# A change to a kernel

A Trainium2 kernel in raw Bass. Each change is traced through the code before it is run; then its result is given, and at the end why.

## The inputs

From the reference program:

~~~python
kernel_name = 'mk_adj_resnorm_d2_adj_512_d1fbb5'
_drawn_inputs = setup_inputs
def setup_inputs(seed: int = 0):
    np.random.seed(seed)
    _w = jnp.asarray
    def _rec_inputs():
        import jax
        import jax.numpy as jnp
        _gk = jax.random.key(seed)
        x = -0.0005207 + 1.001 * jax.random.normal(jax.random.fold_in(_gk, 1), (16, 1024, 512), jnp.float32)
        _a = jax.random.bernoulli(jax.random.fold_in(_gk, 2), 0.015625, (16, 1024, 1024))
        adj = _a.astype(jnp.int32)
        return x, adj
    x, adj = _rec_inputs()
    def _L0_gnn_setup():
        import jax, jax.numpy as jnp
        import numpy as np
        NEG_INF = -1e+30
        NEG_SLOPE = 0.2
        key = jax.random.key(seed)
        k1, k2, k3, k4, k5 = jax.random.split(key, 5)
        B, N, D, H = (2, 2048, 512, 8)
        k = D // H
        return {'x': jax.random.normal(k1, (B, N, D), dtype=jnp.float32), 'A': jax.random.randint(k2, (B, N, N), 0, 2, dtype=jnp.int32), 'W_proj': jax.random.normal(k3, (D, D), dtype=jnp.float32) * (1.0 / np.sqrt(D)), 'W_att': jax.random.normal(k4, (H, 2 * k), dtype=jnp.float32) * (1.0 / np.sqrt(2 * k)), 'b_att': jax.random.normal(k5, (H,), dtype=jnp.float32) * 0.01}
    _L0_gnn_all = _L0_gnn_setup()
    _L0_gnn_in = {k: v for k, v in _L0_gnn_all.items() if k in ('W_proj', 'W_att', 'b_att', )}
    del _L0_gnn_all
    def _L1_gnn_setup():
        import jax, jax.numpy as jnp
        import numpy as np
        NEG_INF = -9000000000000000.0
        ALPHA = 0.2
        key = jax.random.key(seed)
        k1, k2, k3, k4, k5 = jax.random.split(key, 5)
        B, N, F_in, F_out, H = (4, 2048, 512, 64, 8)
        x = jax.random.normal(k1, (B, N, F_in), dtype=jnp.float32)
        adj = jax.random.randint(k2, (B, N, N), 0, 2, dtype=jnp.int32)
        W = jax.random.normal(k3, (H, F_in, F_out), dtype=jnp.float32) * (1.0 / np.sqrt(F_in))
        a1 = jax.random.normal(k4, (H, F_out), dtype=jnp.float32) * (1.0 / np.sqrt(2 * F_out))
        a2 = jax.random.normal(k5, (H, F_out), dtype=jnp.float32) * (1.0 / np.sqrt(2 * F_out))
        return {'x': x, 'adj': adj, 'W': W, 'a1': a1, 'a2': a2}
    _L1_gnn_all = _L1_gnn_setup()
    _L1_gnn_in = {k: v for k, v in _L1_gnn_all.items() if k in ('W', 'a1', 'a2', )}
    del _L1_gnn_all
    return {
        "x": x,
        "adj": adj,
        "L0_gnn_W_proj": _L0_gnn_in["W_proj"],
        "L0_gnn_W_att": _L0_gnn_in["W_att"],
        "L0_gnn_b_att": _L0_gnn_in["b_att"],
        "L1_gnn_W": _L1_gnn_in["W"],
        "L1_gnn_a1": _L1_gnn_in["a1"],
        "L1_gnn_a2": _L1_gnn_in["a2"],
    }
def setup_inputs(seed=0):
    import zlib
    import numpy as np
    out = dict(_drawn_inputs(seed))
    spreads = {}
    factors = {'L0_gnn_b_att': 64.0}
    for name, (base, spread) in spreads.items():
        noise = np.random.default_rng([zlib.crc32(name.encode()), seed]).standard_normal(out[name].shape)
        drawn = base * np.exp(spread * noise) if base else spread * noise
        out[name] = jnp.asarray(drawn.astype(out[name].dtype))
    for name, factor in factors.items():
        out[name] = (out[name] * factor).astype(out[name].dtype)
    return out
~~~

## The kernel

This version passes the check below. Parts that the changes do not touch are left out, as marked.

~~~python
import numpy as np
import concourse.bass as bass
from concourse import mybir
from contextlib import ExitStack
fp32 = mybir.dt.float32
bf16 = mybir.dt.bfloat16
fp8 = mybir.dt.float8e4
int32 = mybir.dt.int32
ALU = mybir.AluOpType
ACT = mybir.ActivationFunctionType
AX = mybir.AxisListType
P = 128
B, N, D = 16, 1024, 512
H, K = 8, 64
T = N // P
F = D // P
KD = K + 1
PARTS = 3
W3 = PARTS * KD
UNITS = 2 * B
SLOPE = 0.2
EPS = 1e-5
EDGE = 2.0 ** -6
SIGN_TO_EDGE = 4
CHUNK = 2
NCHUNK = T // CHUNK
PAIR = 2
PAIRS = T // PAIR
ACCS = 4
assert H * K == D
def gat_two_layers(nc, x, adj, W0, att0, b0, W1, a1, a2, ident_in, select_in, out):
    ctx = ExitStack()
    with ctx:
        def sb(name, shape, dt):
            return ctx.enter_context(nc.sbuf_tensor(name, shape, dt))
        def pb(name, shape, dt):
            return ctx.enter_context(nc.psum_tensor(name, shape, dt))
        def sem(name):
            return ctx.enter_context(nc.semaphore(name))
        ident = sb("ident", [P, P], fp32)
        ident_b = sb("ident_b", [P, P], bf16)
        ones = sb("ones", [P, P], fp32)
        select = sb("select", [P, H, P], bf16)
        weight = [sb(f"weight{l}", [P, F, D], fp32) for l in range(2)]
        score_w = [sb(f"score_w{l}", [P, F, 2 * H], fp32) for l in range(2)]
        score_b = sb("score_b", [P, 2, 2 * H], fp32)
        half_neg = sb("half_neg", [P, PAIR], fp32)
        xs = [sb(f"xs{p}", [P, T, D], fp32) for p in range(2)]
        mask = [sb(f"mask{p}", [P, T, N], fp8) for p in range(2)]
        adj_rows = sb("adj_rows", [P, 2, N], bf16)
        xT = sb("xT", [P, 2, F, P], fp32)
        h_ones = [sb(f"h_ones{q}", [P, T, H, KD], fp32) for q in range(2)]
        sd = [sb(f"sd{q}", [P, T, 2 * H], fp32) for q in range(2)]
        sT = [sb(f"sT{q}", [P, N], bf16) for q in range(2)]
        s_parts = sb("s_parts", [P, T, P], bf16)
# ... lines 56 to 68 left out
        y_parts = [sb(f"y_parts{k}", [P, 2, T, PARTS, KD], bf16) for k in range(2)]
        sums = [sb(f"sums{k}", [P, T, 2, KD], fp32) for k in range(2)]
        den = [sb(f"den{k}", [P, 3, T], fp32) for k in range(2)]
        o = sb("o", [P, T, D], fp32)
        stats = sb("stats", [P, T, 6], fp32)
        mv = sb("mv", [P, T, 2], fp32)
        rstd = sb("rstd", [P, T], fp32)
        shift = sb("shift", [P, T], fp32)
        staged = sb("staged", [P, 2, 2, D], fp32)
        s_ps = pb("s_ps", [P, N], fp32)
        acc = [pb(f"acc{k}", [P, 512], fp32) for k in range(ACCS)]
        misc = pb("misc", [P, 512], fp32)
        misc_b = misc[:, :].bitcast(bf16).rearrange("p (t n) -> p t n", t=T)
        wide = pb("wide", [P, 512], fp32)
        const_in = sem("const_in")
        w_in = sem("w_in")
        att_in = sem("att_in")
        x_in = [[sem(f"x_in{p}{k}") for k in range(PAIRS)] for p in range(2)]
        adj_in = [sem(f"adj_in{k}") for k in range(2)]
        out_stored = [sem(f"out_stored{k}") for k in range(2)]
        setup_dve = sem("setup_dve")
# ... lines 90 to 92 left out
        attended = sem("attended")
        xT_ps = sem("xT_ps")
        h_ps = sem("h_ps")
        sd_ps = sem("sd_ps")
        mask_ps = sem("mask_ps")
        guard_ps = sem("guard_ps")
        sT_ps = sem("sT_ps")
        mean_ps = sem("mean_ps")
        signed = sem("signed")
        xT_copied = sem("xT_copied")
        h_copied = sem("h_copied")
        exps = sem("exps")
        mean_copied = sem("mean_copied")
        rounded = sem("rounded")
# ... lines 107 to 109 left out
        edges = sem("edges")
        rest = sem("rest")
        middle = sem("middle")
        sd_copied = sem("sd_copied")
        mask_copied = sem("mask_copied")
        guard = sem("guard")
        sT_made = sem("sT_made")
        sT_copied = sem("sT_copied")
        dens = sem("dens")
        residual = sem("residual")
# ... lines 120 to 122 left out
        combined = sem("combined")
        summed = sem("summed")
        rstds = sem("rstds")
        GUARD = 6
        def wait(eng, s, value):
            if not isinstance(value, int) or value > 0:
                eng.wait_ge(s, value)
        def stand_apart(eng):
            eng.sem_inc(passed, 1)
        def phases(eng, phase):
            phase(-1, 3)
            phase(0, 0)
            loops = B // 2 - 1
            with eng.Fori(0, loops) as i:
                for phi in (1, 2, 3):
                    phase(i, phi)
                phase(i + 1, 0)
            for phi in (1, 2, 3):
                phase(loops, phi)
            phase(loops + 1, 0)
        def parts_of(pair, phi):
            if not isinstance(pair, int):
                return True, True, True
            u = 4 * pair + phi
            return 0 <= u < UNITS, u + 1 < UNITS, u - 1 >= 0
        def next_phase(pair, phi):
            return (pair, phi + 1) if phi < 3 else (pair + 1, 0)
        def prev_phase(pair, phi):
            return (pair, phi - 1) if phi > 0 else (pair - 1, 3)
# ... lines 152 to 155 left out
        MASK_AT = [(0, 3), (2, 2), (3, 2), (3, 7), (4, 3), (4, 7), (5, 5), (6, 7)]
        TURN_AT = [(2, 5), (3, 0), (3, 3), (3, 6), (4, 1), (4, 4), (5, 0), (5, 3)]
        PROJECT_AT = [(2, 7), (3, 2), (3, 5), (3, 7), (4, 3), (4, 6), (5, 2), (5, 5)]
        def job(places, h, it):
            return places.index((h, it)) if (h, it) in places else None
        def heads_ahead(pair, phi, h):
            attn, prep, _ = parts_of(pair, phi)
            if h < H - 1:
                return (pair, phi, h + 1) if attn else None
            return (*next_phase(pair, phi), 0) if prep else None
        def head_behind(pair, phi, h):
            attn, _, ends = parts_of(pair, phi)
            if h > 0:
                return (pair, phi, h - 1) if attn else None
            return (*prev_phase(pair, phi), H - 1) if ends else None
        def unit(pair, phi):
            return 4 * pair + phi
        block = ctx.enter_context(nc.Block())
        @block.sync
        def _(sp):
            sp.dma_start(ident[:, :], ident_in).then_inc(const_in, 16)
            sp.dma_start(select[:, :, :].bitcast(mybir.dt.uint16), select_in).then_inc(const_in, 16)
            sp.dma_start(weight[0][:, :, :], W0.rearrange("(k p) o -> p k o", p=P)).then_inc(w_in, 16)
            for k in range(F):
                sp.dma_start(weight[1][:, k, :].rearrange("p (h o) -> p h o", h=H),
                             W1[:, k * P:(k + 1) * P, :].rearrange("h p o -> p h o")).then_inc(w_in, 16)
            for n, v in enumerate((att0[:, 0:K], att0[:, K:2 * K], a1, a2)):
                sp.dma_start(o[:, n, :].rearrange("p (h o) -> p h o", h=H),
                             v.rearrange("(a h) o -> a h o", a=1).to_broadcast([P, H, K])).then_inc(att_in, 16)
            sp.dma_start(score_b[:, 0, 0:H], b0.rearrange("(a h) -> a h", a=1).to_broadcast([P, H]))\
              .then_inc(att_in, 16)
            def load_x(g, p, k):
                tiles = slice(k * PAIR, (k + 1) * PAIR)
                src = x[bass.ds(g, 1)].rearrange("a (t p) d -> p (a t) d", p=P)
                sp.dma_start(xs[p][:, tiles, :], src[:, tiles, :]).then_inc(x_in[p][k], 16)
            for k in range(PAIRS):
                load_x(0, 0, k)
            def phase(pair, phi):
                attn, prep, ends = parts_of(pair, phi)
                done = T * unit(*prev_phase(pair, phi))
                g = graph_of(*prev_phase(pair, phi))
                final = ends and phi in (0, 3)
                for k in range(PAIRS):
                    if final:
                        wait(sp, applied, done + 2 * (k + 1))
                        dst = out[bass.ds(g, 1)].rearrange("a (t p) d -> p (a t) d", p=P)
                        sp.dma_start(dst[:, 2 * k:2 * k + 2, :], staged[:, k % 2, :, :])\
                          .then_inc(out_stored[k % 2], 16)
                    if prep and attn and phi in (0, 3):
                        load_x(mask_graph(pair, phi), (phi + 1) % 2, k)
# ... lines 206 to 209 left out
        def _(pool):
# ... lines 211 to 219 left out
            def scale_head(pair, phi, h):
                u, q = unit(pair, phi), phi % 2
                g = H * u + h
                if h == 0:
                    pool.wait_ge(exps, u + 1)
                    pool.wait_ge(h_copied, T * (u + 1))
                for k in range(2):
                    wait(pool, rest, 3 * g - 1 + k)
                    factor = uvpq[q][:, 2 + k, :, h:h + 1].to_broadcast([P, T, KD])
                    nc.gpsimd.tensor_tensor(y[:, k], h_ones[q][:, :, h, :], factor, ALU.mult).then_inc(scaled, 1)
            def rest_of_v(pair, phi, h):
                g = H * unit(pair, phi) + h
                pool.wait_ge(rounded, 2 * g + 1)
                nc.gpsimd.tensor_tensor(y[:, 0], y[:, 0], y_parts[h % 2][:, 0, :, 0, :], ALU.subtract)\
                  .then_inc(rest_v, 1)
            def combine_sums(pair, phi, h):
                u, q = unit(pair, phi), phi % 2
                g = H * u + h
                s = sums[h % 2]
                pool.wait_ge(acc_read, T * (g + 1))
                for k in range(2):
                    factor = uvpq[q][:, k, :, h:h + 1].to_broadcast([P, T, KD])
                    nc.gpsimd.tensor_tensor(s[:, :, k, :], s[:, :, k, :], factor, ALU.mult).then_inc(combined, 1)
                pool.wait_ge(combined, 6 * g + 2)
                nc.gpsimd.tensor_tensor(s[:, :, 0, :], s[:, :, 0, :], s[:, :, 1, :], ALU.add).then_inc(combined, 1)
            def divide_sums(pair, phi, h):
                u, q = unit(pair, phi), phi % 2
                g = H * u + h
                s, r = sums[h % 2], den[h % 2]
                o_h, fill = o[:, :, h * K:(h + 1) * K], s[:, :, 1, 0:K]
                pool.wait_ge(dens, 3 * g + 3)
                if h == 0:
                    wait(pool, residual, T * u)
                    pool.wait_ge(mean_copied, u + 1)
                nc.gpsimd.tensor_tensor(fill, r[:, 0:1, :].rearrange("p a t -> p t a").to_broadcast([P, T, K]),
                                        h_mean[q][:, h:h + 1, :].to_broadcast([P, T, K]), ALU.mult)\
# ... lines 256 to 261 left out
            def rstd_pair(pair, phi, k):
                n = PAIRS * unit(pair, phi) + k
                tiles = slice(k * PAIR, (k + 1) * PAIR)
                pool.wait_ge(normed, 2 * PAIR * (n + 1))
                stand_apart(pool)
                nc.gpsimd.tensor_scalar(rstd[:, tiles], mv[:, tiles, 1], EPS, None, ALU.add).then_inc(rstds, 1)
                nc.gpsimd.tensor_scalar(shift[:, tiles], mv[:, tiles, 0], -1.0, None, ALU.mult).then_inc(rstds, 1)
                pool.wait_ge(rstds, 4 * n + 1)
                nc.gpsimd.tensor_tensor(rstd[:, tiles], rstd[:, tiles], half_neg[:, :], ALU.pow).then_inc(rstds, 1)
                pool.wait_ge(rstds, 4 * n + 3)
                nc.gpsimd.tensor_tensor(shift[:, tiles], shift[:, tiles], rstd[:, tiles], ALU.mult).then_inc(rstds, 1)
# ... lines 273 to 284 left out
            def phase(pair, phi):
                attn, prep, ends = parts_of(pair, phi)
                if phi == 1 and not (isinstance(pair, int) and pair == B // 2 - 1):
                    pool.wait_ge(mask_ps, T * (2 * pair + 2))
                    for it in range(2):
                        load_adj(2 * pair + 2, it)
                for h in range(H):
                    ahead, behind = heads_ahead(pair, phi, h), head_behind(pair, phi, h)
                    norm = prev_phase(pair, phi) if ends and h in (2, 3) else None
                    if ahead:
                        scale_head(*ahead)
                    if norm and h == 2:
                        rstd_pair(*norm, 0)
                    if behind:
                        combine_sums(*behind)
                    if ahead:
                        rest_of_v(*ahead)
                    if norm and h == 3:
                        rstd_pair(*norm, 2)
                    if behind:
                        divide_sums(*behind)
                    if norm:
                        rstd_pair(*norm, 1 if h == 2 else 3)
                    for it in range(T):
                        if prep and job(PROJECT_AT, h, it) is not None:
                            sum_tile(*next_phase(pair, phi), job(PROJECT_AT, h, it))
                        t = job(MASK_AT, h, it)
                        if prep and phi in (0, 3) and t is not None and (t < T - 2 or phi == 3):
                            g = mask_graph(pair, phi)
                            pool.wait_ge(mask_ps, T * g + t + 1)
                            load_adj(g if t < T - 2 else g + 1, (t + 2) % T)
            phases(pool, phase)
        @block.scalar
        def _(act):
            def sign_tile(pair, phi, h, t):
                u, q = unit(pair, phi), phi % 2
                g = H * u + h
                if t == 0:
                    act.wait_ge(s_rows, g + 1)
                    act.wait_ge(sd_copied, T * (u + 1))
                    wait(act, attended, T * (g - 1))
                    stand_apart(act)
                nc.scalar.activation(neg[h % 2][:, t, :], s_ps[:, :], ACT.Sign,
# ... lines 328 to 332 left out
            def copy_xT(pair, phi, t):
                n = T * unit(pair, phi) + t
                act.wait_ge(xT_ps, n + 1)
                wait(act, sd_ps, n - 1)
                nc.scalar.activation(xT[:, t % 2], misc[:, :].rearrange("p (k n) -> p k n", k=F), ACT.Copy)\
                  .then_inc(xT_copied, 1)
            def copy_h(pair, phi, t):
                act.wait_ge(h_ps, T * unit(pair, phi) + t + 1)
                nc.scalar.activation(h_ones[phi % 2][:, t, :, 0:K], wide[:, :].rearrange("p (h o) -> p h o", h=H),
                                     ACT.Copy).then_inc(h_copied, 1)
            def apply_tile(pair, phi, t):
                u, p = unit(pair, phi), phi % 2
                k = t // PAIR
# ... lines 346 to 351 left out
                  .then_inc(applied, 1)
            SIGNS = {0: (0, 1), 1: (2,), 2: (3,), 3: (4,), 4: (5,), 5: (6,), 6: (7,)}
            HIGH = {1: 0, 2: 1}
            APPLY = {(2, 3): 0, (3, 0): 1, (3, 5): 2, (4, 0): 3}
            def phase(pair, phi):
                _, prep, ends = parts_of(pair, phi)
                nxt = next_phase(pair, phi)
                for h in range(H):
                    ahead = heads_ahead(pair, phi, h)
                    for it in range(T):
                        if h == 6 and it == 5 and prep:
                            act.wait_ge(guard, GUARD * (unit(*nxt) + 1))
                            nc.scalar.activation(uvpq[nxt[1] % 2][:, :, :, :], args[:, :, :, :], ACT.Exp)\
                              .then_inc(exps, 1)
                        if ahead:
                            for t in SIGNS.get(it, ()):
                                sign_tile(*ahead, t)
                            if it in HIGH:
                                high_part(*ahead, HIGH[it])
                        if ends and (h, it) in APPLY:
                            for k in range(PAIR):
                                apply_tile(*prev_phase(pair, phi), PAIR * APPLY[h, it] + k)
                        if prep and job(TURN_AT, h, it) is not None:
                            copy_xT(*nxt, job(TURN_AT, h, it))
                        if prep and job(PROJECT_AT, h, it) is not None:
                            copy_h(*nxt, job(PROJECT_AT, h, it))
                    if h == 7 and prep:
                        act.wait_ge(mean_ps, unit(*nxt) + 1)
                        nc.scalar.activation(h_mean[nxt[1] % 2][:, :, :],
                                             wide[:, :].rearrange("p (h o) -> p h o", h=H), ACT.Copy,
                                             scale=1.0 / N).then_inc(mean_copied, 1)
# ... lines 383 to 385 left out
        def _(dve):
            chain = [0]
            def link(ins):
                chain[0] += 1
                ins.then_inc(setup_dve, 1)
                dve.wait_ge(setup_dve, chain[0])
# ... lines 392 to 394 left out
            nc.vector.memset(d_max[:, :], 0.0)
            nc.vector.memset(s_parts[:, :, :], 0.0)
            link(nc.vector.memset(score_b[:, 1, :], 0.0))
            link(nc.vector.memset(score_b[:, 0, H:2 * H], 0.0))
            dve.wait_ge(const_in, 32)
            link(nc.vector.tensor_copy(ident_b[:, :], ident[:, :]))
            dve.wait_ge(w_in, 16 * (1 + F))
            dve.wait_ge(att_in, 16 * 5)
            for l in range(2):
                for n in range(2):
                    vec = o[:, 2 * l + n, :].rearrange("p (a c) -> p a c", a=1).to_broadcast([P, F, D])
                    tmp = o[:, 4:4 + F, :]
                    link(nc.vector.tensor_tensor(tmp, weight[l][:, :, :], vec, ALU.mult))
                    link(nc.vector.tensor_reduce(score_w[l][:, :, n * H:(n + 1) * H],
                                                 tmp.rearrange("p k (h o) -> p k h o", h=H), AX.X, ALU.add))
            def read_acc(pair, phi, h, it):
                g = H * unit(pair, phi) + h
                dve.wait_ge(attended, T * g + it + 1)
                if it == 0:
                    wait(dve, combined, 6 * (g - 1))
                nc.vector.tensor_reduce(sums[h % 2][:, it],
                                        acc[it % ACCS][:, 0:2 * W3].rearrange("p (k s c) -> p k c s", k=2, s=PARTS),
                                        AX.X, ALU.add).then_inc(acc_read, 1)
# ... lines 418 to 445 left out
            def denominators(pair, phi, h):
                g = H * unit(pair, phi) + h
                s, r = sums[h % 2], den[h % 2]
                dve.wait_ge(combined, 6 * g + 3)
                nc.vector.tensor_scalar(r[:, 0, :], s[:, :, 0, K], 0.0, None, ALU.is_equal).then_inc(dens, 1)
                dve.wait_ge(dens, 3 * g + 1)
                nc.vector.tensor_tensor(r[:, 1, :], s[:, :, 0, K], r[:, 0, :], ALU.add).then_inc(dens, 1)
                dve.wait_ge(dens, 3 * g + 2)
                nc.vector.reciprocal(r[:, 2, :], r[:, 1, :]).then_inc(dens, 1)
            def add_residual(pair, phi, t):
                u, p = unit(pair, phi), phi % 2
                if t == 0:
                    dve.wait_ge(combined, 6 * H * (u + 1))
                if phi < 2:
                    nc.vector.scalar_tensor_tensor(xs[p][:, t, :], o[:, t, :], 0.0, xs[p][:, t, :], ALU.max, ALU.add)\
                      .then_inc(residual, 1)
                else:
                    nc.vector.tensor_tensor(xs[p][:, t, :], o[:, t, :], xs[p][:, t, :], ALU.add).then_inc(residual, 1)
            def norm_tile(pair, phi, t):
                n = T * unit(pair, phi) + t
                dve.wait_ge(residual, n + 1)
                nc.vector.bn_stats(stats[:, t, :], xs[phi % 2][:, t, :]).then_inc(normed, 1)
                dve.wait_ge(normed, 2 * n + 1)
                stand_apart(dve)
                nc.vector.bn_aggr(mv[:, t, :], stats[:, t, :]).then_inc(normed, 1)
            def copy_sd(pair, phi, t):
                u = unit(pair, phi)
                dve.wait_ge(sd_ps, T * u + t + 1)
                nc.vector.tensor_tensor(sd[phi % 2][:, t, :], misc[:, 0:2 * H], score_b[:, phi // 2, :], ALU.add)\
                  .then_inc(sd_copied, 1)
            def copy_mask(g, p, it):
                dve.wait_ge(mask_ps, T * g + it + 1)
                stand_apart(dve)
                nc.vector.tensor_scalar(mask[p][:, :, it * P:(it + 1) * P], misc_b, 0.0, EDGE, ALU.is_gt, ALU.mult, saturate=False)\
                  .then_inc(mask_copied, 1)
            def guard_a(pair, phi):
                u, q = unit(pair, phi), phi % 2
                s, d = sd[q][:, :, 0:H], sd[q][:, :, H:2 * H]
                dve.wait_ge(sd_copied, T * (u + 1))
                nc.vector.tensor_reduce(d_max[:, 0:H], d.rearrange("p t h -> p h t"), AX.X, ALU.max)\
                  .then_inc(guard, 1)
                nc.vector.tensor_copy(s_parts[:, :, 0:H], s).then_inc(sT_made, 1)
                dve.wait_ge(sT_made, 4 * u + 1)
                nc.vector.tensor_tensor(s_rest[:, :, :], s, s_parts[:, :, 0:H], ALU.subtract).then_inc(sT_made, 1)
                dve.wait_ge(sT_made, 4 * u + 2)
# ... lines 491 to 516 left out
                nc.vector.tensor_copy(sT[phi % 2][:, :].rearrange("p (t n) -> p t n", t=T), misc_b)\
                  .then_inc(sT_copied, 1)
            EDGES = {1: 0, 3: 1, 5: 2, 7: 3}
            NORM = {(2, 0): 0, (2, 4): 1, (3, 1): 2, (3, 5): 3}
            def phase(pair, phi):
                attn, prep, ends = parts_of(pair, phi)
                nxt, prv = next_phase(pair, phi), prev_phase(pair, phi)
                for h in range(H):
                    ahead, behind = heads_ahead(pair, phi, h), head_behind(pair, phi, h)
                    for it in range(T):
                        if behind and it == 4:
                            denominators(*behind)
                        if ahead and it == 4:
                            rest_of_q(*ahead)
                            middle_part(*ahead, 1)
                        if ahead and it == 5:
                            middle_part(*ahead, 0)
                            low_part(*ahead, 0)
                        if ahead and it == 6:
                            low_part(*ahead, 1)
                        if ahead and it in EDGES:
                            make_edges(*ahead, EDGES[it])
                        if attn:
                            read_acc(pair, phi, h, it)
                        if ends and h == 1 and it < PAIRS:
                            for k in range(PAIR):
                                add_residual(*prv, PAIR * it + k)
                        if ends and (h, it) in NORM:
                            for k in range(PAIR):
                                norm_tile(*prv, PAIR * NORM[h, it] + k)
                        if prep and job(PROJECT_AT, h, it) is not None:
                            copy_sd(*nxt, job(PROJECT_AT, h, it))
                        if prep and phi in (0, 3) and job(MASK_AT, h, it) is not None:
                            copy_mask(mask_graph(pair, phi), (phi + 1) % 2, job(MASK_AT, h, it))
                        if prep and (h, it) == (5, 7):
                            guard_a(*nxt)
                        if prep and h == 6:
                            if it == 1:
                                guard_b(*nxt)
                            if it == 3:
                                guard_c(*nxt)
                            if it == 5:
                                copy_sT(*nxt)
            phases(dve, phase)
        @block.tensor
        def _(pe):
            def rows_of_s(pair, phi, h):
                u, q = unit(pair, phi), phi % 2
                g = H * u + h
                if h == 0:
                    pe.wait_ge(sT_copied, u + 1)
                wait(pe, signed, T * g)
                for k in range(2):
                    last = nc.tensor.matmul(s_ps[:, k * 512:(k + 1) * 512], select[:, h, :],
                                            sT[q][:, k * 512:(k + 1) * 512], start=True, stop=True)
# ... lines 572 to 604 left out
            def project(pair, phi, t):
                u, l = unit(pair, phi), phi // 2
                n = T * u + t
                pe.wait_ge(xT_copied, n + 1)
                if t == 0:
                    wait(pe, mean_copied, u)
                else:
                    pe.wait_ge(h_copied, n)
                for k in range(F):
                    last = nc.tensor.matmul(wide[:, :], xT[:, t % 2, k, :], weight[l][:, k, :],
                                            start=(k == 0), stop=(k == F - 1))
                last.then_inc(h_ps, 1)
                for k in range(F):
                    last = nc.tensor.matmul(misc[:, 0:2 * H], xT[:, t % 2, k, :], score_w[l][:, k, :],
                                            start=(k == 0), stop=(k == F - 1))
                last.then_inc(sd_ps, 1)
            def phase(pair, phi):
                attn, prep, ends = parts_of(pair, phi)
                nxt = next_phase(pair, phi)
                u = unit(*nxt)
                empty = (mask_copied, T * (2 * pair + 1 + phi)) if phi < 2 else (sT_copied, u)
                for h in range(H):
                    ahead = heads_ahead(pair, phi, h)
                    for it in range(T):
                        if ahead and (h, it) == (H - 1, 0):
                            rows_of_s(*ahead)
                        if it == T - 1 and h != H - 2:
                            after = (pair, phi, h + 2) if h < H - 2 else (*nxt, 1)
                            if (attn if h < H - 2 else prep):
                                rows_of_s(*after)
                        if attn:
                            attend(pair, phi, h, it)
                        if not prep:
                            continue
                        if job(TURN_AT, h, it) is not None:
                            wait(pe, *empty)
                            transpose_x(*nxt, job(TURN_AT, h, it))
                        if job(PROJECT_AT, h, it) is not None:
                            t = job(PROJECT_AT, h, it)
                            project(*nxt, t)
                            empty = (sd_copied, T * u + t + 1)
                        if h == 6 and it == 0:
                            wait(pe, *empty)
                            pe.wait_ge(guard, GUARD * u + 1)
                            nc.tensor.transpose(misc[:, 0:P], d_max[:, :], ident[:, :]).then_inc(guard_ps, 1)
                        if h == 6 and it == 2:
                            pe.wait_ge(guard, GUARD * u + 3)
                            nc.tensor.matmul(misc[:, 0:H], ones[:, :], d_diag[:, :], start=True, stop=True)\
                              .then_inc(guard_ps, 1)
                        if h == 6 and it == 4:
                            pe.wait_ge(guard, GUARD * u + 4)
                            pe.wait_ge(sT_made, 4 * (u + 1))
                            for t in range(T):
                                last = nc.tensor.transpose(misc_b[:, t, :], s_parts[:, t, :], ident_b[:, :])
                            last.then_inc(sT_ps, 1)
                            empty = (sT_copied, u + 1)
                        if phi in (0, 3) and job(MASK_AT, h, it) is not None:
                            g, t = mask_graph(pair, phi), job(MASK_AT, h, it)
                            wait(pe, *empty)
                            transpose_mask(g, t)
                            empty = (mask_copied, T * g + t + 1)
                        if h == 7 and it == 3:
                            pe.wait_ge(summed, (T - 1) * (u + 1))
                            pe.wait_ge(h_copied, T * (u + 1))
                            nc.tensor.matmul(wide[:, :], ones[:, :], h_sum[:, :], start=True, stop=True)\
                              .then_inc(mean_ps, 1)
            pe.wait_ge(setup_dve, 3 + 8)
            phases(pe, phase)
def kernel(x, adj, L0_gnn_W_proj, L0_gnn_W_att, L0_gnn_b_att, L1_gnn_W, L1_gnn_a1, L1_gnn_a2):
    import concourse.bacc as bacc
    from concourse.bass_utils import run_bass_kernel_spmd
    nc = bacc.Bacc("TRN2", target_bir_lowering=False, num_devices=1)
    select = np.zeros((P, H, P), np.uint16)
# ... lines 678 to 686 left out
    aps = [nc.dram_tensor(f"in_{n}", a.shape, mybir.dt.from_np(a.dtype), kind="ExternalInput").ap()
           for n, a in ins.items()]
    out = nc.dram_tensor("out_x", (B, N, D), fp32, kind="ExternalOutput").ap()
# ... lines 690 to 693 left out
~~~

## The check

Each version is built for the chip and then run in the instruction-level simulator with its race detector on. The run must end, and the outputs must be finite and agree with the reference within bounds. A version can fail by a data race, a semaphore race, a deadlock, NaN or inf, wrong values, a read of memory that it has not written, or a refusal by the build. The simulator fills memory that was never written with NaN and refuses most reads of bytes that still belong to an earlier tile.

## Change 1, to the kernel above

~~~diff
--- before.py
+++ after.py
@@ -26,6 +26,7 @@
 NCHUNK = T // CHUNK
 PAIR = 2
 PAIRS = T // PAIR
+HALF = D // 2
 ACCS = 4
 assert H * K == D
 def gat_two_layers(nc, x, adj, W0, att0, b0, W1, a1, a2, ident_in, select_in, out):
@@ -41,9 +42,10 @@
         ident_b = sb("ident_b", [P, P], bf16)
         ones = sb("ones", [P, P], fp32)
         select = sb("select", [P, H, P], bf16)
-        weight = [sb(f"weight{l}", [P, F, D], fp32) for l in range(2)]
-        score_w = [sb(f"score_w{l}", [P, F, 2 * H], fp32) for l in range(2)]
-        score_b = sb("score_b", [P, 2, 2 * H], fp32)
+        weight = [sb(f"weight{l}", [P, F, D + 2 * H], fp32) for l in range(2)]
+        score_w = [w[:, :, HALF:HALF + 2 * H] for w in weight]
+        att_vec = sb("att_vec", [P, 4, D], fp32)
+        score_b = sb("score_b", [P, 2, H], fp32)
         half_neg = sb("half_neg", [P, PAIR], fp32)
         xs = [sb(f"xs{p}", [P, T, D], fp32) for p in range(2)]
         mask = [sb(f"mask{p}", [P, T, N], fp8) for p in range(2)]
@@ -69,7 +71,7 @@
         y_parts = [sb(f"y_parts{k}", [P, 2, T, PARTS, KD], bf16) for k in range(2)]
         sums = [sb(f"sums{k}", [P, T, 2, KD], fp32) for k in range(2)]
         den = [sb(f"den{k}", [P, 3, T], fp32) for k in range(2)]
-        o = sb("o", [P, T, D], fp32)
+        o = [sb(f"o{k}", [P, T, K], fp32) for k in range(2)]
         stats = sb("stats", [P, T, 6], fp32)
         mv = sb("mv", [P, T, 2], fp32)
         rstd = sb("rstd", [P, T], fp32)
@@ -80,9 +82,9 @@
         misc = pb("misc", [P, 512], fp32)
         misc_b = misc[:, :].bitcast(bf16).rearrange("p (t n) -> p t n", t=T)
         wide = pb("wide", [P, 512], fp32)
-        const_in = sem("const_in")
-        w_in = sem("w_in")
-        att_in = sem("att_in")
+        ident_loaded = sem("ident_loaded")
+        select_loaded = sem("select_loaded")
+        layer_in = [sem(f"layer_in{l}") for l in range(2)]
         x_in = [[sem(f"x_in{p}{k}") for k in range(PAIRS)] for p in range(2)]
         adj_in = [sem(f"adj_in{k}") for k in range(2)]
         out_stored = [sem(f"out_stored{k}") for k in range(2)]
@@ -93,13 +95,13 @@
         attended = sem("attended")
         xT_ps = sem("xT_ps")
         h_ps = sem("h_ps")
-        sd_ps = sem("sd_ps")
         mask_ps = sem("mask_ps")
         guard_ps = sem("guard_ps")
         sT_ps = sem("sT_ps")
         mean_ps = sem("mean_ps")
         signed = sem("signed")
         xT_copied = sem("xT_copied")
+        half_copied = sem("half_copied")
         h_copied = sem("h_copied")
         exps = sem("exps")
         mean_copied = sem("mean_copied")
@@ -110,7 +112,6 @@
         edges = sem("edges")
         rest = sem("rest")
         middle = sem("middle")
-        sd_copied = sem("sd_copied")
         mask_copied = sem("mask_copied")
         guard = sem("guard")
         sT_made = sem("sT_made")
@@ -168,28 +169,45 @@
             if h > 0:
                 return (pair, phi, h - 1) if attn else None
             return (*prev_phase(pair, phi), H - 1) if ends else None
+        def head_before(pair, phi, h):
+            attn, _, ends = parts_of(pair, phi)
+            if h > 1:
+                return (pair, phi, h - 2) if attn else None
+            return (*prev_phase(pair, phi), H - 2 + h) if ends else None
         def unit(pair, phi):
             return 4 * pair + phi
         block = ctx.enter_context(nc.Block())
         @block.sync
         def _(sp):
-            sp.dma_start(ident[:, :], ident_in).then_inc(const_in, 16)
-            sp.dma_start(select[:, :, :].bitcast(mybir.dt.uint16), select_in).then_inc(const_in, 16)
-            sp.dma_start(weight[0][:, :, :], W0.rearrange("(k p) o -> p k o", p=P)).then_inc(w_in, 16)
-            for k in range(F):
-                sp.dma_start(weight[1][:, k, :].rearrange("p (h o) -> p h o", h=H),
-                             W1[:, k * P:(k + 1) * P, :].rearrange("h p o -> p h o")).then_inc(w_in, 16)
-            for n, v in enumerate((att0[:, 0:K], att0[:, K:2 * K], a1, a2)):
-                sp.dma_start(o[:, n, :].rearrange("p (h o) -> p h o", h=H),
-                             v.rearrange("(a h) o -> a h o", a=1).to_broadcast([P, H, K])).then_inc(att_in, 16)
-            sp.dma_start(score_b[:, 0, 0:H], b0.rearrange("(a h) -> a h", a=1).to_broadcast([P, H]))\
-              .then_inc(att_in, 16)
             def load_x(g, p, k):
                 tiles = slice(k * PAIR, (k + 1) * PAIR)
                 src = x[bass.ds(g, 1)].rearrange("a (t p) d -> p (a t) d", p=P)
                 sp.dma_start(xs[p][:, tiles, :], src[:, tiles, :]).then_inc(x_in[p][k], 16)
-            for k in range(PAIRS):
+            def by_head(vector):
+                return vector.rearrange("(a h) o -> a h o", a=1).to_broadcast([P, H, K])
+            def load_vector(l, n, vector):
+                sp.dma_start(att_vec[:, 2 * l + n, :].rearrange("p (h o) -> p h o", h=H), by_head(vector))\
+                  .then_inc(layer_in[l], 16)
+            halves = (slice(0, HALF), slice(HALF + 2 * H, D + 2 * H))
+            sp.dma_start(ident[:, :], ident_in).then_inc(ident_loaded, 16)
+            load_x(0, 0, 0)
+            for n, cols in enumerate(halves):
+                sp.dma_start(weight[0][:, :, cols], W0.rearrange("(k p) o -> p k o", p=P)
+                             [:, :, n * HALF:(n + 1) * HALF]).then_inc(layer_in[0], 16)
+            load_vector(0, 0, att0[:, 0:K])
+            load_vector(0, 1, att0[:, K:2 * K])
+            sp.dma_start(score_b[:, 0, :], b0.rearrange("(a h) -> a h", a=1).to_broadcast([P, H]))\
+              .then_inc(layer_in[0], 16)
+            for k in range(1, PAIRS):
                 load_x(0, 0, k)
+            sp.dma_start(select[:, :, :].bitcast(mybir.dt.uint16), select_in).then_inc(select_loaded, 16)
+            for k in range(F):
+                for n, cols in enumerate(halves):
+                    sp.dma_start(weight[1][:, k, cols].rearrange("p (h o) -> p h o", h=H // 2),
+                                 W1[n * (H // 2):(n + 1) * (H // 2), k * P:(k + 1) * P, :]
+                                 .rearrange("h p o -> p h o")).then_inc(layer_in[1], 16)
+            load_vector(1, 0, a1)
+            load_vector(1, 1, a2)
             def phase(pair, phi):
                 attn, prep, ends = parts_of(pair, phi)
                 done = T * unit(*prev_phase(pair, phi))
@@ -246,10 +264,10 @@
                 u, q = unit(pair, phi), phi % 2
                 g = H * u + h
                 s, r = sums[h % 2], den[h % 2]
-                o_h, fill = o[:, :, h * K:(h + 1) * K], s[:, :, 1, 0:K]
+                o_h, fill = o[h % 2][:, :, :], s[:, :, 1, 0:K]
                 pool.wait_ge(dens, 3 * g + 3)
+                wait(pool, residual, g - 1)
                 if h == 0:
-                    wait(pool, residual, T * u)
                     pool.wait_ge(mean_copied, u + 1)
                 nc.gpsimd.tensor_tensor(fill, r[:, 0:1, :].rearrange("p a t -> p t a").to_broadcast([P, T, K]),
                                         h_mean[q][:, h:h + 1, :].to_broadcast([P, T, K]), ALU.mult)\
@@ -293,18 +311,18 @@
                     norm = prev_phase(pair, phi) if ends and h in (2, 3) else None
                     if ahead:
                         scale_head(*ahead)
-                    if norm and h == 2:
-                        rstd_pair(*norm, 0)
+                    if norm:
+                        rstd_pair(*norm, 0 if h == 2 else 3)
                     if behind:
                         combine_sums(*behind)
                     if ahead:
                         rest_of_v(*ahead)
-                    if norm and h == 3:
-                        rstd_pair(*norm, 2)
+                    if norm and h == 2:
+                        rstd_pair(*norm, 1)
                     if behind:
                         divide_sums(*behind)
-                    if norm:
-                        rstd_pair(*norm, 1 if h == 2 else 3)
+                    if norm and h == 2:
+                        rstd_pair(*norm, 2)
                     for it in range(T):
                         if prep and job(PROJECT_AT, h, it) is not None:
                             sum_tile(*next_phase(pair, phi), job(PROJECT_AT, h, it))
@@ -321,7 +339,7 @@
                 g = H * u + h
                 if t == 0:
                     act.wait_ge(s_rows, g + 1)
-                    act.wait_ge(sd_copied, T * (u + 1))
+                    act.wait_ge(h_copied, T * (u + 1))
                     wait(act, attended, T * (g - 1))
                     stand_apart(act)
                 nc.scalar.activation(neg[h % 2][:, t, :], s_ps[:, :], ACT.Sign,
@@ -333,13 +351,19 @@
             def copy_xT(pair, phi, t):
                 n = T * unit(pair, phi) + t
                 act.wait_ge(xT_ps, n + 1)
-                wait(act, sd_ps, n - 1)
+                wait(act, h_ps, 2 * (n - 1))
                 nc.scalar.activation(xT[:, t % 2], misc[:, :].rearrange("p (k n) -> p k n", k=F), ACT.Copy)\
                   .then_inc(xT_copied, 1)
             def copy_h(pair, phi, t):
-                act.wait_ge(h_ps, T * unit(pair, phi) + t + 1)
-                nc.scalar.activation(h_ones[phi % 2][:, t, :, 0:K], wide[:, :].rearrange("p (h o) -> p h o", h=H),
-                                     ACT.Copy).then_inc(h_copied, 1)
+                n = T * unit(pair, phi) + t
+                for k, bank, done in ((1, misc, half_copied), (0, wide, h_copied)):
+                    heads = slice(k * (H // 2), (k + 1) * (H // 2))
+                    act.wait_ge(h_ps, 2 * n + 2 - k)
+                    if bank is wide:
+                        nc.scalar.activation(sd[phi % 2][:, t, :], wide[:, HALF:HALF + 2 * H], ACT.Copy)
+                    nc.scalar.activation(h_ones[phi % 2][:, t, heads, 0:K],
+                                         bank[:, 0:HALF].rearrange("p (h o) -> p h o", h=H // 2), ACT.Copy)\
+                      .then_inc(done, 1)
             def apply_tile(pair, phi, t):
                 u, p = unit(pair, phi), phi % 2
                 k = t // PAIR
@@ -352,7 +376,7 @@
                   .then_inc(applied, 1)
             SIGNS = {0: (0, 1), 1: (2,), 2: (3,), 3: (4,), 4: (5,), 5: (6,), 6: (7,)}
             HIGH = {1: 0, 2: 1}
-            APPLY = {(2, 3): 0, (3, 0): 1, (3, 5): 2, (4, 0): 3}
+            APPLY = {(2, 1): 0, (2, 4): 1, (2, 7): 2, (3, 2): 3}
             def phase(pair, phi):
                 _, prep, ends = parts_of(pair, phi)
                 nxt = next_phase(pair, phi)
@@ -395,18 +419,21 @@
             nc.vector.memset(d_max[:, :], 0.0)
             nc.vector.memset(s_parts[:, :, :], 0.0)
             link(nc.vector.memset(score_b[:, 1, :], 0.0))
-            link(nc.vector.memset(score_b[:, 0, H:2 * H], 0.0))
-            dve.wait_ge(const_in, 32)
+            dve.wait_ge(ident_loaded, 16)
             link(nc.vector.tensor_copy(ident_b[:, :], ident[:, :]))
-            dve.wait_ge(w_in, 16 * (1 + F))
-            dve.wait_ge(att_in, 16 * 5)
-            for l in range(2):
-                for n in range(2):
-                    vec = o[:, 2 * l + n, :].rearrange("p (a c) -> p a c", a=1).to_broadcast([P, F, D])
-                    tmp = o[:, 4:4 + F, :]
-                    link(nc.vector.tensor_tensor(tmp, weight[l][:, :, :], vec, ALU.mult))
-                    link(nc.vector.tensor_reduce(score_w[l][:, :, n * H:(n + 1) * H],
-                                                 tmp.rearrange("p k (h o) -> p k h o", h=H), AX.X, ALU.add))
+            def score_weights(l, n, half):
+                cols = slice(half * HALF, (half + 1) * HALF)
+                w = weight[l][:, :, 0:HALF] if half == 0 else weight[l][:, :, HALF + 2 * H:D + 2 * H]
+                vec = att_vec[:, 2 * l + n, cols].rearrange("p (a c) -> p a c", a=1).to_broadcast([P, F, HALF])
+                tmp = staged[:, half].rearrange("p a d -> p (a d)").rearrange("p (k c) -> p k c", k=F)
+                link(nc.vector.tensor_tensor(tmp, w, vec, ALU.mult))
+                first = n * H + half * (H // 2)
+                link(nc.vector.tensor_reduce(score_w[l][:, :, first:first + H // 2],
+                                             tmp.rearrange("p k (h o) -> p k h o", h=H // 2), AX.X, ALU.add))
+            dve.wait_ge(layer_in[0], 16 * 5)
+            for n in range(2):
+                for half in range(2):
+                    score_weights(0, n, half)
             def read_acc(pair, phi, h, it):
                 g = H * unit(pair, phi) + h
                 dve.wait_ge(attended, T * g + it + 1)
@@ -452,27 +479,22 @@
                 nc.vector.tensor_tensor(r[:, 1, :], s[:, :, 0, K], r[:, 0, :], ALU.add).then_inc(dens, 1)
                 dve.wait_ge(dens, 3 * g + 2)
                 nc.vector.reciprocal(r[:, 2, :], r[:, 1, :]).then_inc(dens, 1)
-            def add_residual(pair, phi, t):
-                u, p = unit(pair, phi), phi % 2
-                if t == 0:
-                    dve.wait_ge(combined, 6 * H * (u + 1))
+            def add_residual(pair, phi, h):
+                p = phi % 2
+                x_h, o_h = xs[p][:, :, h * K:(h + 1) * K], o[h % 2][:, :, :]
+                dve.wait_ge(combined, 6 * (H * unit(pair, phi) + h + 1))
                 if phi < 2:
-                    nc.vector.scalar_tensor_tensor(xs[p][:, t, :], o[:, t, :], 0.0, xs[p][:, t, :], ALU.max, ALU.add)\
-                      .then_inc(residual, 1)
+                    nc.vector.scalar_tensor_tensor(x_h, o_h, 0.0, x_h, ALU.max, ALU.add).then_inc(residual, 1)
                 else:
-                    nc.vector.tensor_tensor(xs[p][:, t, :], o[:, t, :], xs[p][:, t, :], ALU.add).then_inc(residual, 1)
+                    nc.vector.tensor_tensor(x_h, o_h, x_h, ALU.add).then_inc(residual, 1)
             def norm_tile(pair, phi, t):
                 n = T * unit(pair, phi) + t
-                dve.wait_ge(residual, n + 1)
+                if t == 0:
+                    dve.wait_ge(residual, H * (unit(pair, phi) + 1))
                 nc.vector.bn_stats(stats[:, t, :], xs[phi % 2][:, t, :]).then_inc(normed, 1)
                 dve.wait_ge(normed, 2 * n + 1)
                 stand_apart(dve)
                 nc.vector.bn_aggr(mv[:, t, :], stats[:, t, :]).then_inc(normed, 1)
-            def copy_sd(pair, phi, t):
-                u = unit(pair, phi)
-                dve.wait_ge(sd_ps, T * u + t + 1)
-                nc.vector.tensor_tensor(sd[phi % 2][:, t, :], misc[:, 0:2 * H], score_b[:, phi // 2, :], ALU.add)\
-                  .then_inc(sd_copied, 1)
             def copy_mask(g, p, it):
                 dve.wait_ge(mask_ps, T * g + it + 1)
                 stand_apart(dve)
@@ -481,10 +503,12 @@
             def guard_a(pair, phi):
                 u, q = unit(pair, phi), phi % 2
                 s, d = sd[q][:, :, 0:H], sd[q][:, :, H:2 * H]
-                dve.wait_ge(sd_copied, T * (u + 1))
+                dve.wait_ge(h_copied, T * (u + 1))
                 nc.vector.tensor_reduce(d_max[:, 0:H], d.rearrange("p t h -> p h t"), AX.X, ALU.max)\
                   .then_inc(guard, 1)
-                nc.vector.tensor_copy(s_parts[:, :, 0:H], s).then_inc(sT_made, 1)
+                bias = score_b[:, phi // 2:phi // 2 + 1, :].to_broadcast([P, T, H])
+                nc.vector.tensor_tensor(s_parts[:, :, 0:H], s, bias, ALU.add)
+                nc.vector.tensor_tensor(s, s, bias, ALU.add).then_inc(sT_made, 1)
                 dve.wait_ge(sT_made, 4 * u + 1)
                 nc.vector.tensor_tensor(s_rest[:, :, :], s, s_parts[:, :, 0:H], ALU.subtract).then_inc(sT_made, 1)
                 dve.wait_ge(sT_made, 4 * u + 2)
@@ -517,13 +541,16 @@
                 nc.vector.tensor_copy(sT[phi % 2][:, :].rearrange("p (t n) -> p t n", t=T), misc_b)\
                   .then_inc(sT_copied, 1)
             EDGES = {1: 0, 3: 1, 5: 2, 7: 3}
-            NORM = {(2, 0): 0, (2, 4): 1, (3, 1): 2, (3, 5): 3}
+            NORM = {(1, 2): 0, (2, 0): 1, (2, 2): 2, (3, 0): 3}
             def phase(pair, phi):
                 attn, prep, ends = parts_of(pair, phi)
                 nxt, prv = next_phase(pair, phi), prev_phase(pair, phi)
                 for h in range(H):
                     ahead, behind = heads_ahead(pair, phi, h), head_behind(pair, phi, h)
+                    before = head_before(pair, phi, h)
                     for it in range(T):
+                        if before and it == 0:
+                            add_residual(*before)
                         if behind and it == 4:
                             denominators(*behind)
                         if ahead and it == 4:
@@ -538,14 +565,13 @@
                             make_edges(*ahead, EDGES[it])
                         if attn:
                             read_acc(pair, phi, h, it)
-                        if ends and h == 1 and it < PAIRS:
-                            for k in range(PAIR):
-                                add_residual(*prv, PAIR * it + k)
+                        if isinstance(pair, int) and (pair, phi) == (0, 0) and 1 <= h <= 4 and it == 2:
+                            if h == 1:
+                                dve.wait_ge(layer_in[1], 16 * (2 * F + 2))
+                            score_weights(1, (h - 1) // 2, (h - 1) % 2)
                         if ends and (h, it) in NORM:
                             for k in range(PAIR):
                                 norm_tile(*prv, PAIR * NORM[h, it] + k)
-                        if prep and job(PROJECT_AT, h, it) is not None:
-                            copy_sd(*nxt, job(PROJECT_AT, h, it))
                         if prep and phi in (0, 3) and job(MASK_AT, h, it) is not None:
                             copy_mask(mask_graph(pair, phi), (phi + 1) % 2, job(MASK_AT, h, it))
                         if prep and (h, it) == (5, 7):
@@ -565,6 +591,8 @@
                 g = H * u + h
                 if h == 0:
                     pe.wait_ge(sT_copied, u + 1)
+                if isinstance(pair, int) and g == 0:
+                    pe.wait_ge(select_loaded, 16)
                 wait(pe, signed, T * g)
                 for k in range(2):
                     last = nc.tensor.matmul(s_ps[:, k * 512:(k + 1) * 512], select[:, h, :],
@@ -606,18 +634,17 @@
                 u, l = unit(pair, phi), phi // 2
                 n = T * u + t
                 pe.wait_ge(xT_copied, n + 1)
-                if t == 0:
-                    wait(pe, mean_copied, u)
-                else:
-                    pe.wait_ge(h_copied, n)
-                for k in range(F):
-                    last = nc.tensor.matmul(wide[:, :], xT[:, t % 2, k, :], weight[l][:, k, :],
-                                            start=(k == 0), stop=(k == F - 1))
-                last.then_inc(h_ps, 1)
-                for k in range(F):
-                    last = nc.tensor.matmul(misc[:, 0:2 * H], xT[:, t % 2, k, :], score_w[l][:, k, :],
-                                            start=(k == 0), stop=(k == F - 1))
-                last.then_inc(sd_ps, 1)
+                if isinstance(pair, int) and n == 0:
+                    pe.wait_ge(setup_dve, 2 + 8)
+                for bank, cols in ((misc, slice(HALF + 2 * H, D + 2 * H)), (wide, slice(0, HALF + 2 * H))):
+                    if bank is wide and t == 0:
+                        wait(pe, mean_copied, u)
+                    elif bank is wide:
+                        pe.wait_ge(h_copied, n)
+                    for k in range(F):
+                        last = nc.tensor.matmul(bank[:, 0:cols.stop - cols.start], xT[:, t % 2, k, :],
+                                                weight[l][:, k, cols], start=(k == 0), stop=(k == F - 1))
+                    last.then_inc(h_ps, 1)
             def phase(pair, phi):
                 attn, prep, ends = parts_of(pair, phi)
                 nxt = next_phase(pair, phi)
@@ -642,7 +669,7 @@
                         if job(PROJECT_AT, h, it) is not None:
                             t = job(PROJECT_AT, h, it)
                             project(*nxt, t)
-                            empty = (sd_copied, T * u + t + 1)
+                            empty = (half_copied, T * u + t + 1)
                         if h == 6 and it == 0:
                             wait(pe, *empty)
                             pe.wait_ge(guard, GUARD * u + 1)
@@ -668,7 +695,9 @@
                             pe.wait_ge(h_copied, T * (u + 1))
                             nc.tensor.matmul(wide[:, :], ones[:, :], h_sum[:, :], start=True, stop=True)\
                               .then_inc(mean_ps, 1)
-            pe.wait_ge(setup_dve, 3 + 8)
+                if isinstance(pair, int) and (pair, phi) == (0, 0):
+                    pe.wait_ge(setup_dve, 2 + 16)
+            pe.wait_ge(setup_dve, 2)
             phases(pe, phase)
 def kernel(x, adj, L0_gnn_W_proj, L0_gnn_W_att, L0_gnn_b_att, L1_gnn_W, L1_gnn_a1, L1_gnn_a2):
     import concourse.bacc as bacc
~~~

### Trace

1. Hunks in order.
- `HALF` = 256.
- `weight[l]` widens to 528 columns, with `score_w` as the view 256:272; new `att_vec` (8192 B per partition); `score_b` shrinks to [P,2,H].
- `o` becomes two [P,T,K] tiles: 16384 B down to 4096 B.
- Semaphores: `ident_loaded`, `select_loaded`, `layer_in`, `half_copied` are added; `const_in`, `w_in`, `att_in`, `sd_ps`, `sd_copied` go.
- `head_before` is new; the loads are reordered and split into halves.
- `divide_sums` writes `o[h % 2]` after `residual >= g - 1`; the `rstd_pair` calls move.
- ACT: `sign_tile`, `copy_xT` waits change; `copy_h` reads `misc` and `wide` and writes `sd`; `APPLY` moves earlier.
- DVE: `score_weights` uses `staged` as scratch; `add_residual` works per head; `copy_sd` goes; `guard_a` adds the bias; `NORM` moves; layer-1 score weights run in phase (0,0).
- PE: `select_loaded` wait; `project` fills `misc`, then `wide`; the `setup_dve` waits change.

2. Space: SBUF changes by +512 + 8192 − 64 − 12288 B, a decrease. Matmul outputs are 256 and 272 fp32 columns, each within a bank.

3. DMA counts. `layer_in[0]` gets 2 + 2 + 1 = 5 DMAs and the wait is `16 * 5`. `layer_in[1]` gets 8 + 2 = 10 and the wait is `16 * (2 * F + 2)` = 160. Both are full totals. The weight loads skip columns 256:272, which only DVE writes.

4. `setup_dve`. Two printed links (the `score_b` memset, the `ident_b` copy) give 2, matching the old 3 less the removed memset. Layer 0 adds 2·2·2 = 8, so `2 + 8` is met before `project` with n = 0. Layer 1 adds 8 at h = 1..4 of phase (0,0), and PE waits `2 + 16` at the end of that phase. `weight[1]` is first used for unit 2, projected in phase (0,1). Closed by that wait.

5. Scratch in `staged`. Each `link` makes DVE wait on its own instruction, so `tmp` reuse is ordered. Phase (0,0) has u = 0, so `ends` is false and no `apply_tile` runs there. The first apply, in phase (0,1), depends on `normed` counts that DVE raises after the last link wait. The waits of `apply_tile` are left out. Shape: `staged[:, half]` is 1024 elements, F·HALF = 1024.

6. Head layout. Half 0 holds heads 0–3, half 1 heads 4–7; `first = n * H + half * 4` gives score columns 0, 4, 8, 12. `wide[:, 256:272]` is then s (8) and d (8), as `sd` expects. `copy_h` sends `misc` to heads 4:8 and `wide` to heads 0:4. Consistent.

7. `h_ps` now rises twice per tile: 2n+1 for `misc`, 2n+2 for `wide`. `copy_h` waits `2n + 2 - k`: 2n+1 for k = 1, 2n+2 for k = 0. `copy_xT` for n = 2 waits 2, the last matmul of tile 0, which read the same `xT` slot; for n = 255 it waits 508 = tile 253 done. n = 1 waits 0 on a fresh slot.

8. Bank `misc` in `project`. The wait `xT_copied >= n + 1` frees it from tile n's transpose. Could a later transpose sit in it? TURN/PROJECT alternate: (2,5)/(2,7), (3,0)/(3,2), (3,3)/(3,5), (3,6)/(3,7), through (5,3)/(5,5). A mask job at (2,2), (3,2), (3,7), (4,3), (4,7) precedes a turn, which waits `empty`; at shared positions the project comes first and the mask waits `half_copied`. DVE's `copy_mask` read of `misc` and ACT's read are thereby separated. `wide` is guarded by `h_copied >= n` or `mean_copied`; the h_sum matmul waits `h_copied`.

9. The `sd` copy carries no increment. Of its readers, `guard_a` and `sign_tile` wait `h_copied`, raised by the next ACT instruction. The Trainium skill's page "PSUM — Partial Sum Buffer" states that the ScalarE queue is strict FIFO; whether a later completion covers the earlier write it does not say outright. The passing code has the same shape in its unlinked memsets before a link, which supports but does not prove it. Overwrite of `sd[q]` for unit u+2 happens in phase u+1 from (2,7); the last reads by `sign_tile` for unit u are counted in `signed`, which PE waits for in `rows_of_s` before the project whose `h_ps` ACT waits for, and DVE's reads in `guard_a` lie two phases back behind `guard`/`sT_made` waits.

10. `guard_a`. First `s_parts = s + bias` without increment, then `s = s + bias` in place: a write after a read on one engine with no wait between. Both read the unbiased `s`, so values agree with the old `copy_sd` then copy. The subtract waits `sT_made >= 4u + 1`, raised by the second instruction, and reads `s_parts` from the first: the same reliance on in-order completion as step 9. The skill's warning on VectorE concerns a read after a write with no semaphore; here a semaphore and an intervening op stand between. The d half had zero bias before, so it is unchanged. `sign_tile` waits `s_rows`, which follows `sT_copied`, so it runs after the in-place add. A detector strict on same-engine write-after-read is the open risk.

11. `residual` now counts heads: `add_residual` for head g makes g+1. `divide_sums` g waits g−1, i.e. head g−2 added, the previous reader of `o[h % 2]`. `add_residual` g waits `combined >= 6(g+1)`, the full six of head g. Cycle? Pool divides head g at step g+1; DVE adds it at step g+2, it = 0. The divide needs `dens` from DVE step g+1, it = 4, and `residual` from step g: both earlier. The last heads 6, 7 of unit 31 are added in phase (8,0) at h = 0, 1 through `ends`.

12. `xs[p]` is now updated during its own phase. Its transposes ran in the prior phase and are ordered through `h_copied` and the attention chain. The loads into `xs[(phi+1) % 2]` are unchanged; for phi = 0 and 3 they follow `applied` waits, except in phase (0,0), where `xs[1]` is fresh. `norm_tile` t = 0 waits `H(u+1)`, reached at (1,0), before NORM at (1,2); later tiles follow that wait in the DVE stream.

13. Norm scheduling. DVE norms at (1,2), (2,0), (2,2), (3,0). Pool step 2: rstd 0 needs (1,2); `combine_sums` needs `acc_read` of step 1; rstd 1 needs (2,0), which follows `add_residual` of head 0, divided at pool step 1; rstd 2 follows `divide_sums`, needing DVE (2,4). DVE (2,4) needs `combined` from pool, issued without needing later DVE work. rstd 3 at step 3 needs (3,0), after the add of head 1, divided at pool step 2. Order 0,1,2,3 keeps the `rstds` counts.

14. Does the earlier APPLY block ACT? Apply 2 at (2,7) needs rstd 2, hence DVE (2,4), whose `read_acc` needs attends (2,0..3) and `middle_part` needs `high_part` from ACT (2,1), (2,2). Apply 0 at (2,1) needs pool's step 1 complete and `scale_head`; apply 1 at (2,4) needs DVE (2,0). PE (2,7) `project` needs `copy_xT` at ACT (2,5), before apply 2. Apply 3 at (3,2) needs DVE (3,0), which needs `make_edges` (2,7) on signs issued by (2,6), and attends up to (3,0), the last of them behind PE's `project` at (2,7), which waits on ACT for nothing later than `copy_xT` at (2,5). `rows_of_s` at PE (2,7) needs those same signs. No cycle is found. Turns at (2,5), (3,0), (3,3), (3,6) for tiles 0–3 now follow applies earlier than before; `transpose_x` waits are left out.

15. Weighing. Counts, layouts and schedules close on printed lines. The riskiest new accesses are the uncounted `sd` copy, closed by `h_copied` on the following ACT instruction, and the unwaited read-then-write of `s` in `guard_a`, closed only by DVE queue order. A data race report there is possible, not certain. The forecast is a pass.

Verdict before the run: it passes the check (chance of passing: 66 in 100).

### Result

The version passed the check.

## Why change 1 passed

A near version failed with a data race:

~~~text
PsumBankConflict: PSUM bank conflict (core 0): Activation READ(wide) and the earlier DVE READ(wide) both use PSUM bank 7, partitions 0-31, and nothing orders them: the earlier instruction is DVE instruction #19 and engine Activation is only synchronized with DVE instructions through #18.
Prior Instruction I-5035 : DVE TensorTensor wait:S[h_ps]>=2 out=[dt.float32@sd0_set:[[128, 128], [1, 16]]] in=[dt.float32@wide_set+256:[[512, 128], [1, 16]], dt.float32@score_b_set:[[32, 128], [1, 16]]] op=AluOpType.add  update:S[sd_copied]++1
[cut]
~~~

From that version to this one (the hunks that bear on the fault; 9 others are left out):

~~~diff
--- before.py
+++ after.py
@@ -361,4 +360,6 @@
                     heads = slice(k * (H // 2), (k + 1) * (H // 2))
                     act.wait_ge(h_ps, 2 * n + 2 - k)
+                    if bank is wide:
+                        nc.scalar.activation(sd[phi % 2][:, t, :], wide[:, HALF:HALF + 2 * H], ACT.Copy)
                     nc.scalar.activation(h_ones[phi % 2][:, t, heads, 0:K],
                                          bank[:, 0:HALF].rearrange("p (h o) -> p h o", h=H // 2), ACT.Copy)\
@@ -496,9 +496,4 @@
                 stand_apart(dve)
                 nc.vector.bn_aggr(mv[:, t, :], stats[:, t, :]).then_inc(normed, 1)
-            def copy_sd(pair, phi, t):
-                u = unit(pair, phi)
-                dve.wait_ge(h_ps, 2 * (T * u + t + 1))
-                nc.vector.tensor_tensor(sd[phi % 2][:, t, :], wide[:, HALF:HALF + 2 * H], score_b[:, phi // 2, :], ALU.add)\
-                  .then_inc(sd_copied, 1)
             def copy_mask(g, p, it):
                 dve.wait_ge(mask_ps, T * g + it + 1)
@@ -576,6 +573,4 @@
                             for k in range(PAIR):
                                 norm_tile(*prv, PAIR * NORM[h, it] + k)
-                        if prep and job(PROJECT_AT, h, it) is not None:
-                            copy_sd(*nxt, job(PROJECT_AT, h, it))
                         if prep and phi in (0, 3) and job(MASK_AT, h, it) is not None:
                             copy_mask(mask_graph(pair, phi), (phi + 1) % 2, job(MASK_AT, h, it))
~~~

The change moves the score columns into `wide[:, HALF:HALF + 2 * H]`, the same PSUM bank that `copy_h` empties on ScalarE. That bank is where it could most easily have broken. The deciding rule comes from the Trainium skill's page "PSUM — Partial Sum Buffer": two engines on one bank and quadrant at once collide, read against read and disjoint columns included.

The near version kept `copy_sd` on VectorE, reading `wide` after `h_ps >= 2 * (T * u + t + 1)`. The `wide` half of `copy_h` waits `2 * n + 2 - k` with k = 0, the same count, 2 for tile 0. One increment released both readers and nothing ordered them. The message shows the VectorE side: I-5035, `wait:S[h_ps]>=2`, input `wide_set+256`, update `sd_copied`. The Activation read is likely the `wide[:, 0:HALF]` copy. The kernel above escaped this because `copy_sd` read `misc` while ScalarE read `wide`.

The line that keeps this version right is `nc.scalar.activation(sd[phi % 2][:, t, :], wide[:, HALF:HALF + 2 * H], ACT.Copy)` under `if bank is wide`. Every printed read of `wide` is now on ScalarE, and the next matmul into it waits `h_copied` or `mean_copied`. The bias moves to `guard_a`, in SBUF. A chip was not run.

The trace in hindsight. Steps 7 to 9 decided it: the doubled `h_ps` count, the waits guarding `wide`, and `sd` covered by `h_copied`. Step 8 checked two engines on `misc` but never stated that `wide` has a single reading engine, which is the risk the near version exposes. Step 9 is right in "DVE's reads in `guard_a` lie two phases back": `guard_a` for unit u runs at (5,7) of phase u−1, while the overwrite is in phase u+1, so the distance holds for `guard_a` itself; the step stands. Step 2 is false in its sum: it adds the 512 B by which the two `weight` tensors widen but omits the 512 B freed when the two `score_w` tensors become views, so the change is 8192 − 64 − 12288 = −4160 B per partition, still a decrease. On steps 9 and 10 the pass shows only that the detector reported nothing for these pairs. Steps 5, 12 and 14 rested on left-out lines.

To carry over. When a change packs two matmul results into one PSUM bank, list the engines that read that bank and the counts they wait on. Two engines released by the same increment, with nothing else ordering them, collide on one bank and quadrant even on disjoint columns, so let one engine read both parts, make one wait for the other, or keep the parts in different banks.
